# A change to a kernel

A Trainium2 kernel in raw Bass. Each change is traced through the code before it is run; then its result is given, and at the end why.

## The inputs

From the reference program:

~~~python
kernel_name = 'mk_gnn_resnorm_d4_gnn_r8_8be140'
~~~

The reference program's inputs, by name, type and shape:

~~~text
x: float32 [6250, 128]
src: int32 [106250]
dst: int32 [106250]
edge_attr_32: float32 [106250, 32]
edge_attr_50: float32 [106250, 50]
edge_weight: float32 [106250]
L0_gnn_Wq: float32 [8, 128, 16]
L0_gnn_bq: float32 [8, 16]
L0_gnn_Wk: float32 [8, 128, 16]
L0_gnn_bk: float32 [8, 16]
L0_gnn_Wv: float32 [8, 128, 16]
L0_gnn_bv: float32 [8, 16]
L0_gnn_We: float32 [8, 16]
L0_gnn_Wskip: float32 [8, 128, 16]
L0_gnn_bskip: float32 [8, 16]
L0_gnn_Wo: float32 [128, 128]
L0_gnn_bo: float32 [128]
L0_gnn_gamma: float32 [128]
L0_gnn_beta: float32 [128]
L1_gnn_W1: float32 [128, 288]
L1_gnn_b1: float32 [128]
L1_gnn_W2: float32 [128, 128]
L1_gnn_b2: float32 [128]
L1_gnn_Wu: float32 [128, 128]
L1_gnn_bu: float32 [128]
L1_gnn_gamma: float32 [128]
L1_gnn_beta: float32 [128]
L2_gnn_mlp_w0: float32 [128, 50]
L2_gnn_mlp_b0: float32 [128]
L2_gnn_mlp_w2: float32 [128, 128]
L2_gnn_mlp_b2: float32 [128]
L2_gnn_lin1_w: float32 [128, 128]
L2_gnn_lin2_w: float32 [128, 128]
L2_gnn_lin2_b: float32 [128]
L2_gnn_lin_w: float32 [128, 128]
L2_gnn_lin_b: float32 [128]
L3_gnn_W_in: float32 [128, 128]
L3_gnn_b_in: float32 [128]
L3_gnn_W_out: float32 [128, 128]
L3_gnn_b_out: float32 [128]
L3_gnn_w_ih: float32 [384, 256]
L3_gnn_w_hh: float32 [384, 128]
L3_gnn_b_ih: float32 [384]
L3_gnn_b_hh: float32 [384]
~~~

## The kernel

This version passes the check below. Parts that the changes do not touch are left out, as marked.

~~~python
from contextlib import ExitStack
import concourse.bass as bass
from concourse import mybir
F32 = mybir.dt.float32
I32 = mybir.dt.int32
BF16 = mybir.dt.bfloat16
ALU = mybir.AluOpType
ACT = mybir.ActivationFunctionType
AX_X = mybir.AxisListType.X
PE_ENGINE = mybir.EngineType.PE
DVE_ENGINE = mybir.EngineType.DVE
SP_ENGINE = mybir.EngineType.SP
P = 128
N = 6250
E = 106250
F = 128
H = 8
D = F // H
A1, A2 = 32, 50
NB = -(-N // P)
# ... lines 21 to 26 stand in the diff
CHUNK = -(-(E + P) // P)
EP = CHUNK * P
NOWHERE = 1 << 20
REV = F + 2
PIECE = 10
G = 4
JC = -(-TILES // P)
SQ = 8
SP_PARTS = TILES // SQ
SL = SQ * P
FAR = -1.0e30
LN_EPS = 1e-5
LOG2 = 0.6931471805599453
assert R == 4 and U == 4 and TILES % SQ == 0 and NB <= BATCHES // R - 1
C_EX, C_EW, C_CNT, C_END = F, F + H, F + 2 * H, F + 2 * H + 1
QW = F + H
BIASES, BIAS_N = {}, 0
for _name, _width in (("L0_bias4", 4 * F), ("L0_bo", F), ("L1_b1", F), ("L1_bu", F), ("L2_mlp_b2", F), ("L2_lin2_b", F), ("L2_lin_b", F)):
    BIASES[_name] = (BIAS_N, BIAS_N + _width)
    BIAS_N += _width
ACC0, ACC_N = 0, NT * C_END + 6
B1_0 = ACC_N
B1_N = 2 * H * SL - ACC_N
B2_0 = B1_0 + B1_N
B2_N = TILES * H
ARENA = B2_0 + B2_N
def at_least(eng, sem, value, tick):
    if isinstance(value, int):
        if value > 0:
            eng.wait_ge(sem, value)
        return
    eng.wait_ge(sem, value)
    eng.sem_inc(tick, 1)
def rounds(eng, count, ring, step, peeled=1):
    for k in range(count):
        step(k, k // ring, k % ring)
def staggered(eng, count, ring, parts, peeled=2):
    def step(k, i, r):
        for lag, part in parts:
            if isinstance(k, int) and not lag <= k < count + lag:
                continue
            at = k - lag
            part(at, at // ring if isinstance(k, int) else (i if r >= lag else i - 1), (r - lag) % ring)
    rounds(eng, count, ring, step, peeled)
    for k in range(count, count + max(lag for lag, part in parts)):
        step(k, k // ring, k % ring)
def bias(c, name):
    a, b = BIASES[name]
    return c.bias_rows[:, a:b]
class Core:
    def __init__(self, nc):
        self.nc, self.used, self.w = nc, [], {}
    def semaphore(self, name):
        self.used.append(self.nc.alloc_semaphore(name=name))
        return self.used[-1]
    def clear_semaphores(self):
        self.nc.clear_and_free_semaphores(self.used)
        self.nc.all_engine_barrier()
        self.used = []
def arena(c, start, shape, dtype=F32):
    n = 1
    for s in shape:
        n *= s
    words = n if dtype != BF16 else n // 2
    ap = c.arena[:, start:start + words]
    if dtype != F32:
        ap = ap.bitcast(dtype)
    if len(shape) == 2:
        return ap.rearrange("p (a b) -> p a b", b=shape[1])
    if len(shape) == 3:
        return ap.rearrange("p (a b c) -> p a b c", b=shape[1], c=shape[2])
    return ap
def wide(ap, n):
    return ap.unsqueeze(2).broadcast_to([ap.shape[0], ap.shape[1], n])
def over(ap, n):
    return ap.unsqueeze(1).broadcast_to([ap.shape[0], n, ap.shape[1]])
def stage_setup(nc, c, t):
    with ExitStack() as ctx:
        sem = lambda n: c.semaphore(n)
        loaded, base, ready, cleared = sem("su_loaded"), sem("su_base"), sem("su_ready"), sem("su_cleared")
# ... lines 107 to 164 left out
def stage_lists(nc, c, t):
    with ExitStack() as ctx:
        sem = lambda n: c.semaphore(n)
# ... lines 168 to 370 left out
def sweep(nc, c, name, sources, products, vector=None, scalar=None, store=None, beside=None):
    with ExitStack() as ctx:
        sem = lambda n: c.semaphore(name + n)
# ... lines 374 to 449 left out
def vector_scalar_stage(nc, c, name, steps):
    with ExitStack() as ctx:
        done = c.semaphore(name + "_done")
        block = ctx.enter_context(nc.Block())
        def run(eng, mine):
            for n, (who, step) in enumerate(steps):
                if who == mine:
                    if n:
                        eng.wait_ge(done, n)
                    step(eng).then_inc(done, 1)
        @block.vector
        def _(dve):
            run(dve, "v")
        @block.scalar
        def _(act):
            run(act, "s")
def piece_stage(nc, c, name, steps, beside=None):
    with ExitStack() as ctx:
        pieces = [slice(a, a + PIECE) for a in range(0, NT, PIECE)]
        done = [c.semaphore(f"{name}_done{j}") for j in range(len(pieces))]
        made = c.semaphore(name + "_made")
        block = ctx.enter_context(nc.Block())
        def run(eng, mine):
            for n, (who, step) in enumerate(steps):
                if who == mine:
                    for j, at in enumerate(pieces):
                        if n:
                            eng.wait_ge(done[j], n)
                        if who == "p":
                            eng.wait_ge(made, j + 1)
                        step(eng, at).then_inc(done[j], 1)
        @block.vector
        def _(dve):
            run(dve, "v")
        @block.scalar
        def _(act):
            run(act, "s")
        if beside:
            @block.gpsimd
            def _(pool):
                for at in pieces:
                    beside(pool, at).then_inc(made, 1)
                run(pool, "p")
def norm_steps(c, y, squares, small, to):
    s, r = small[:, 0, :], small[:, 1, :]
    return [
        ("v", lambda e, at: e.tensor_reduce(s[:, at], y[:, at, :], AX_X, ALU.add)),
        ("v", lambda e, at: e.tensor_scalar(s[:, at], s[:, at], 1.0 / F, None, ALU.mult)),
        ("v", lambda e, at: e.tensor_tensor(y[:, at, :], y[:, at, :], wide(s[:, at], F), ALU.subtract)),
        ("s", lambda e, at: e.activation(squares[:, at, :], y[:, at, :], ACT.Square)),
        ("v", lambda e, at: e.tensor_reduce(s[:, at], squares[:, at, :], AX_X, ALU.add)),
        ("v", lambda e, at: e.tensor_scalar(s[:, at], s[:, at], 1.0 / F, LN_EPS, ALU.mult, ALU.add)),
        ("s", lambda e, at: e.activation(r[:, at], s[:, at], ACT.Sqrt)),
        ("v", lambda e, at: e.reciprocal(s[:, at], r[:, at])),
        ("v", lambda e, at: e.tensor_tensor(to[:, at, :], y[:, at, :], wide(s[:, at], F), ALU.mult)),
    ]
def norm_stage(nc, c, name, y, squares, small, first=(), affine=None, plus=None):
    if affine is None:
        piece_stage(nc, c, name, list(first) + norm_steps(c, y, squares, small, c.x))
        return
    gamma, beta = affine
    piece_stage(nc, c, name, list(first) + norm_steps(c, y, squares, small, y) + [
        ("v", lambda e, at: e.tensor_tensor(y[:, at, :], y[:, at, :], over(gamma, PIECE), ALU.mult)),
        ("p", lambda e, at: e.tensor_tensor(y[:, at, :], y[:, at, :], plus[:, at, :], ALU.add)),
    ] + norm_steps(c, y, squares, small, c.x),
                beside=lambda pool, at: pool.tensor_tensor(plus[:, at, :], c.x[:, at, :], over(beta, PIECE), ALU.add))
def split_steps(full, parts):
    return [
        ("s", lambda e: e.activation(parts[0], full, ACT.Copy)),
        ("v", lambda e: e.tensor_tensor(full, full, parts[0], ALU.subtract)),
        ("s", lambda e: e.activation(parts[1], full, ACT.Copy)),
        ("v", lambda e: e.tensor_tensor(full, full, parts[1], ALU.subtract)),
        ("s", lambda e: e.activation(parts[2], full, ACT.Copy)),
    ]
def split_pieces(full, parts, rest=None):
    rest = full if rest is None else rest
    return [
        ("s", lambda e, at: e.activation(parts[0][:, at, :], full[:, at, :], ACT.Copy)),
        ("v", lambda e, at: e.tensor_tensor(rest[:, at, :], full[:, at, :], parts[0][:, at, :], ALU.subtract)),
        ("s", lambda e, at: e.activation(parts[1][:, at, :], rest[:, at, :], ACT.Copy)),
# ... lines 530 to 535 stand in the diff
        for sem, per in freed:
            if isinstance(sem, list):
                at_least(pool, sem[r], per * i, None)
# ... lines 539 to 544 stand in the diff
    return isinstance(k, int) and k == 0
def loaded_values(nc, row, k, engine, top):
    return nc.values_load_multi_w_load_instructions(
        row[:, bass.ds(k * U, U)], engines=(engine,), min_val=0, max_val=top,
        skip_runtime_bounds_check_because="the vector engine made them within these bounds")[1]
class Adds:
    def __init__(self, nc, dve, acc, buckets, psum, width, k, summed, added, tick):
        self.which = loaded_values(nc, buckets, k, DVE_ENGINE, NT - 1)
        self.dve, self.acc, self.psum, self.width, self.k, self.added, self.tick = dve, acc, psum, width, k, added, tick
        self.summed = summed
    def one(self, u):
        if u == 0:
            at_least(self.dve, self.summed, self.k + 1, self.tick)
        before = self.k * U + u
        if not isinstance(before, int) or before > 0:
            self.dve.wait_ge(self.added, before)
        to = self.acc[:, bass.ds(self.which[u], 1), 0:self.width].rearrange("p one f -> p (one f)")
        self.dve.tensor_tensor(to, to, self.psum[:, u, 0:self.width], ALU.add).then_inc(self.added, 1)
def between(make_adds, steps):
    adds = None
    for n in range(max(U, len(steps))):
        if n < len(steps):
            steps[n]()
        if n == 0 and make_adds:
            adds = make_adds()
        if adds and n < U:
            adds.one(n)
def load_local_rows(sp, c, rows, k, r, arrived):
    src = c.local_rows[bass.ds(k * U, U), :].rearrange("(one u) f -> one (u f)", one=1)
    sp.dma_start(rows[:, r, :], src.broadcast_to([P, U * P])).then_inc(arrived[r], 16)
def stage_attention_scores(nc, c):
    with ExitStack() as ctx:
        sem = lambda n: c.semaphore("at_" + n)
        sb = lambda n, s, d: ctx.enter_context(nc.sbuf_tensor("at_" + n, s, d))
        ring = sb("ring", [P, R, U, 2 * F], F32)
        rows, hot_t, prod, we = sb("rows", [P, R, U * P], BF16), sb("hot_t", [P, R, U, P], BF16), sb("prod", [P, 2, U, F], F32), sb("we", [P, 2, U, H], F32)
        rank, match = sb("rank", [P, CHUNK], F32), sb("match", [P, CHUNK], F32)
        pq = ctx.enter_context(nc.psum_tensor("at_pq", [P, 2, U, 256], F32))
        arrived, kept = [sem(f"arrived{r}") for r in range(R)], [sem(f"kept{r}") for r in range(R)]
        rows_in = [sem(f"rows{r}") for r in range(R)]
        hots, queried, producted, reduced, weighed, scored, ranked, tick = (
            sem(n) for n in ("hots", "queried", "producted", "reduced", "weighed", "scored", "ranked", "tick"))
        block = ctx.enter_context(nc.Block())
        @block.gpsimd
        def _(pool):
            gather_rows(pool, c, c.kv, ring, arrived, [(producted, 1), (kept, 16)])
        @block.sync
        def _(sp):
            def step(k, i, r):
                at_least(sp, hots, k - R + 1, tick)
                load_local_rows(sp, c, rows, k, r, rows_in)
                if not is_first(k):
                    keep(k - 1, i if r else i - 1, (r - 1) % R)
            def keep(k, i, r):
                at_least(sp, arrived[r], 16 * U * (i + 1), tick)
                sp.dma_start(c.values[bass.ds(k, 1), :, :, :].rearrange("one p u f -> p (one u) f"), ring[:, r, :, F:2 * F]).then_inc(kept[r], 16)
            rounds(sp, BATCHES, R, step)
            keep(BATCHES - 1, BATCHES // R - 1, R - 1)
            for r in range(R):
                sp.wait_ge(kept[r], 16 * BATCHES // R)
        @block.tensor
        def _(pe):
            def step(k, i, r):
                q = r % 2
                which = loaded_values(nc, c.bucket_d, k, PE_ENGINE, NT - 1)
                at_least(pe, hots, k + 1, tick)
                at_least(pe, weighed, k - 1, tick)
                at_least(pe, producted, k - 1, tick)
                for u in range(U):
                    for n, part in enumerate(c.query_parts):
                        ins = pe.matmul(pq[:, q, u, 0:QW], hot_t[:, r, u, :],
                                        part[:, bass.ds(which[u], 1), :].rearrange("p one f -> p (one f)"),
                                        start=(n == 0), stop=(n == 2))
                ins.then_inc(queried, 1)
            rounds(pe, BATCHES, R, step)
        @block.vector
        def _(dve):
            def one_hot(k, i, r):
                at_least(dve, rows_in[r], 16 * (i + 1), tick)
                at_least(dve, queried, k - R + 1, tick)
                dve.tensor_scalar(hot_t[:, r, :, :].rearrange("p u f -> p (u f)"), rows[:, r, :], c.part[:, 0:1], None, ALU.is_equal).then_inc(hots, 1)
            def products(k, i, r):
                q = r % 2
                at_least(dve, queried, k + 1, tick)
                at_least(dve, arrived[r], 16 * U * (i + 1), tick)
# ... lines 630 to 812 left out
def stage_attention_sums(nc, c):
    with ExitStack() as ctx:
        sem = lambda n: c.semaphore("as_" + n)
# ... lines 816 to 826 left out
        arrived = [sem(f"arrived{r}") for r in range(R)]
# ... lines 828 to 830 left out
        def _(pool):
# ... lines 832 to 835 left out
            def step(k, i, r):
                at_least(pool, arrived[r], 16 * (i + 1), tick)
# ... lines 838 to 843 left out
        def _(sp):
            sp.dma_start(c.slots.rearrange("(p n) -> p n", p=P), c.slot_of[:, :]).then_inc(kept, 16)
            def step(k, i, r):
                at_least(sp, messages, k - R + 1, tick)
                sp.dma_start(ring[:, r, :, :].rearrange("p u f -> p (u f)"), c.values[bass.ds(k, 1), :, :, :].rearrange("one p u f -> p (one u f)"))\
                    .then_inc(arrived[r], 16)
# ... lines 850 to 913 left out
def stage_edges(nc, c, name, table, acc, buckets, local, layer):
    with ExitStack() as ctx:
        sem = lambda n: c.semaphore(name + n)
# ... lines 917 to 921 left out
        arrived, attributes = [sem(f"arrived{r}") for r in range(R)], [sem(f"attributes{r}") for r in range(R)]
# ... lines 923 to 944 left out
        def _(pool):
            gather_rows(pool, c, table, ring, arrived, [(freed, 1)])
# ... lines 947 to 1021 left out
        def _(dve):
# ... lines 1023 to 1044 left out
            def message(k, i, r):
                q = r % 2
                if layer == 1:
                    at_least(dve, ready, k + 1, tick)
                    at_least(dve, arrived[r], 16 * U * (i + 1), tick)
                    at_least(dve, sent, k - 1, tick)
                    dve.tensor_tensor(tmp[:, q, :, :], ph[:, q, :, :], ring[:, r, :, :], ALU.add).then_inc(first, 1)
                if layer == 2:
                    at_least(dve, third, k + 1, tick)
                    at_least(dve, arrived[r], 16 * U * (i + 1), tick)
# ... lines 1055 to 1196 left out
              vector=lambda e, k, po: e.scalar_tensor_tensor(out=at_tile(mid, k), in0=b_both[:, :], scalar=c.count[:, bass.ds(k, 1)],
                                                             in1=po[:, 0:F], op0=ALU.mult, op1=ALU.add))
        norm_stage(nc, c, "norm1", y, mid, small,
                   first=[("v", lambda e, at: e.scalar_tensor_tensor(out=y[:, at, :], in0=mid[:, at, :], scalar=0.0, in1=c.x[:, at, :], op0=ALU.max, op1=ALU.add))],
                   affine=(c.w["gamma"][:, :], c.w["beta"][:, :]), plus=arena(c, ACC0, [NT, F]))
def filter_layer(nc, c, t, small):
    with ExitStack() as ctx:
        load_weights(nc, c, ctx, t, "l2", natural=[(n, "L2_" + n) for n in ("mlp_w0", "mlp_b0", "mlp_w2", "lin1", "lin2", "lin")])
        acc, h1, z = arena(c, ACC0, [NT, F]), arena(c, B1_0, [NT, F]), arena(c, B2_0, [NT, F])
        sweep(nc, c, "l2in", [(lambda k: at_tile(c.x, k), P)], [(0, c.w["lin1"][:, :], 0, F)],
              vector=lambda e, k, po: e.tensor_copy(at_tile(h1, k), po[:, 0:F]),
              scalar=[lambda e, k, po, ring: e.activation(ring[:, 0:F], po[:, 0:F], ACT.Copy)],
              store=lambda k: [(tile_rows(c.table3, k), 0, F)])
        stage_edges(nc, c, "e2_", c.table, acc, c.bucket_d, c.local_d, layer=2)
        vector_scalar_stage(nc, c, "l2sum", [("v", lambda e: e.tensor_tensor(h1, h1, acc, ALU.add))])
        sweep(nc, c, "l2mid", [(lambda k: at_tile(h1, k), P)], [(None, bias(c, "L2_lin2_b"), 0, F), (0, c.w["lin2"][:, :], 0, F)],
              vector=lambda e, k, po: e.tensor_copy(at_tile(z, k), po[:, 0:F]))
        piece_stage(nc, c, "l2soft", [
            ("v", lambda e, at: e.tensor_scalar(h1[:, at, :], z[:, at, :], 0.0, None, ALU.max)),
            ("s", lambda e, at: e.activation(z[:, at, :], z[:, at, :], ACT.Abs)),
            ("s", lambda e, at: e.activation(z[:, at, :], z[:, at, :], ACT.Exp, scale=-1.0)),
            ("s", lambda e, at: e.activation(z[:, at, :], z[:, at, :], ACT.Ln, bias=c.ones[:, 0:1])),
            ("v", lambda e, at: e.scalar_tensor_tensor(out=h1[:, at, :], in0=h1[:, at, :], scalar=-LOG2, in1=z[:, at, :], op0=ALU.add, op1=ALU.add)),
        ])
        sweep(nc, c, "l2out", [(lambda k: at_tile(h1, k), P)], [(None, bias(c, "L2_lin_b"), 0, F), (0, c.w["lin"][:, :], 0, F)],
              vector=lambda e, k, po: e.tensor_tensor(at_tile(z, k), po[:, 0:F], at_tile(c.x, k), ALU.add))
        norm_stage(nc, c, "norm2", z, h1, small)
def stage_rows_by_src(nc, c):
    with ExitStack() as ctx:
        sem = lambda n: c.semaphore("rs_" + n)
        sb = lambda n, s, d=F32: ctx.enter_context(nc.sbuf_tensor("rs_" + n, s, d))
        out = sb("out", [P, R, U, REV])
        rows, hot_t = sb("rows", [P, R, U * P], BF16), sb("hot_t", [P, R, U, P])
        ph = ctx.enter_context(nc.psum_tensor("rs_ph", [P, 2, U, F], F32))
        rows_in, scattered = [sem(f"rows{r}") for r in range(R)], [sem(f"scattered{r}") for r in range(R)]
        start, hots_t, ready, packed, tabled, tick = (sem(n) for n in ("start", "hots_t", "ready", "packed", "tabled", "tick"))
        PACKS = 2
        block = ctx.enter_context(nc.Block())
        @block.sync
        def _(sp):
            def step(k, i, r):
                at_least(sp, hots_t, k - R + 1, tick)
                load_local_rows(sp, c, rows, k, r, rows_in)
            sp.dma_start(c.table3.rearrange("t p f -> p t f"), c.x[:, :, :]).then_inc(tabled, 16)
            rounds(sp, BATCHES, R, step)
            sp.wait_ge(tabled, 16)
        @block.vector
        def _(dve):
            dve.memset(out[:, :, :, F:F + 1], 1.0).then_inc(start, 1)
            def step(k, i, r):
                at_least(dve, rows_in[r], 16 * (i + 1), tick)
                at_least(dve, ready, k - R + 1, tick)
                dve.tensor_scalar(hot_t[:, r, :, :].rearrange("p u f -> p (u f)"), rows[:, r, :], c.part[:, 0:1], None, ALU.is_equal).then_inc(hots_t, 1)
            rounds(dve, BATCHES, R, step)
        @block.tensor
        def _(pe):
            def step(k, i, r):
                q = r % 2
                which = loaded_values(nc, c.bucket_d, k, PE_ENGINE, NT - 1)
                at_least(pe, hots_t, k + 1, tick)
                at_least(pe, packed, PACKS * (k - 1), tick)
                for u in range(U):
                    ins = pe.matmul(ph[:, q, u, :], hot_t[:, r, u, :], c.x[:, bass.ds(which[u], 1), :].rearrange("p one f -> p (one f)"),
                                    start=True, stop=True)
                ins.then_inc(ready, 1)
            rounds(pe, BATCHES, R, step)
        @block.scalar
        def _(act):
            def step(k, i, r):
                at = bass.ds(k * U, U)
                at_least(act, scattered[r], 16 * U * i, tick)
                act.activation(out[:, r, :, F + 1], c.src_local[:, at], ACT.Copy).then_inc(packed, 1)
                at_least(act, ready, k + 1, tick)
                act.activation(out[:, r, :, 0:F], ph[:, r % 2, :, :], ACT.Copy).then_inc(packed, 1)
            act.wait_ge(start, 1)
            rounds(act, BATCHES, R, step)
        @block.gpsimd
        def _(pool):
            table = c.by_src.rearrange("b p u f -> (b p u) f")
            for k in range(BATCHES):
# ... lines 1277 to 1282 stand in the diff
            for r in range(R):
                pool.wait_ge(scattered[r], 16 * U * BATCHES // R)
def stage_both_ways(nc, c, fwd, rev):
    with ExitStack() as ctx:
        sem = lambda n: c.semaphore("bw_" + n)
        sb = lambda n, s, d=F32: ctx.enter_context(nc.sbuf_tensor("bw_" + n, s, d))
        ring, hot = [sb("ring_f", [P, R, U, F]), sb("ring_r", [P, R, U, REV])], [sb("hot_f", [P, R, U, P]), sb("hot_r", [P, R, U, P])]
        pa = [ctx.enter_context(nc.psum_tensor("bw_pa" + n, [P, 2, U, 256], F32)) for n in "fr"]
        start, tick = sem("start"), sem("tick")
        arrived = [[sem(f"arrived_{n}{r}") for r in range(R)] for n in "fr"]
        hots, summed, added = ([sem(f"{what}_{n}") for n in "fr"] for what in ("hots", "summed", "added"))
        accs, buckets = (fwd, rev), (c.bucket_d, c.bucket_s)
        block = ctx.enter_context(nc.Block())
        @block.gpsimd
        def _(pool):
            gather_rows(pool, c, c.table, ring[0], arrived[0], [(summed[0], 1)])
        @block.sync
        def _(sp):
            def step(k, i, r):
                at_least(sp, summed[1], k - R + 1, tick)
                sp.dma_start(ring[1][:, r, :, :].rearrange("p u f -> p (u f)"), c.by_src[bass.ds(k, 1), :, :, :].rearrange("one p u f -> p (one u f)"))\
                    .then_inc(arrived[1][r], 16)
            rounds(sp, BATCHES, R, step)
        @block.tensor
        def _(pe):
            def step(k, i, r):
                for way in (1, 0):
                    at_least(pe, hots[way], k + 1, tick)
                    if way == 0:
                        at_least(pe, arrived[0][r], 16 * U * (i + 1), tick)
                    at_least(pe, added[way], U * (k - 1), tick)
                    for u in range(U):
                        to, lhs = pa[way][:, r % 2, u, :], hot[way][:, r, u, :]
                        if way:
                            ins = pe.matmul(to[:, 0:F + 1], lhs, ring[1][:, r, u, 0:F + 1], start=True, stop=True)
                        else:
                            ins = pe.matmul(to[:, 0:F], lhs, ring[0][:, r, u, :], start=True, stop=True)
                    ins.then_inc(summed[way], 1)
            rounds(pe, BATCHES, R, step)
        @block.vector
        def _(dve):
            dve.memset(fwd, 0.0).then_inc(start, 1)
            dve.memset(rev, 0.0).then_inc(start, 1)
            dve.wait_ge(start, 2)
            def step(k, i, r):
                def one_hot(way):
                    at_least(dve, summed[way], k - R + 1, tick)
                    if way:
                        at_least(dve, arrived[1][r], 16 * (i + 1), tick)
                    inside = ring[1][:, r, :, F + 1] if way else c.local_d[:, bass.ds(k * U, U)]
                    dve.tensor_tensor(hot[way][:, r, :, :], over(c.j[:, 0:P], U), wide(inside, P), ALU.is_equal).then_inc(hots[way], 1)
                known = k if isinstance(k, int) else R
                if known < BATCHES:
                    one_hot(1)
                    one_hot(0)
                if known >= 2:
                    pair = [Adds(nc, dve, accs[way], buckets[way], pa[way][:, r % 2, :, :], F + way, k - 2, summed[way], added[way], tick)
                            for way in range(2)]
                    for u in range(U):
                        pair[1].one(u)
                        pair[0].one(u)
            rounds(dve, BATCHES, R, step)
            for k in (BATCHES, BATCHES + 1):
                step(k, k // R, k % R)
            for way in range(2):
                dve.wait_ge(added[way], BATCHES * U)
def gated_layer(nc, c, t, small, out):
    with ExitStack() as ctx:
        load_weights(nc, c, ctx, t, "l3", natural=[(n, "L3_" + n) for n in ("w_in", "w_out", "wih1", "wih2", "whh", "b_in_col", "b_out_col")],
                     rows=[("b_ih", "L3_b_ih"), ("b_hh", "L3_b_hh")])
        fwd, rev = arena(c, ACC0, [NT, F + 1]), arena(c, B1_0, [NT, F + 1])
        stage_rows_by_src(nc, c)
        stage_both_ways(nc, c, fwd, rev)
        p_in = ctx.enter_context(nc.sbuf_tensor("l3_p_in", [P, 3 * F], F32))
        p_out = ctx.enter_context(nc.sbuf_tensor("l3_p_out", [P, 3 * F], F32))
        gate_rows = ctx.enter_context(nc.sbuf_tensor("l3_gate_rows", [9, 4 * F], BF16))
        seen = ctx.enter_context(nc.sbuf_tensor("l3_seen", [P, NT, 9], F32))
        with ExitStack() as inner:
            made = c.semaphore("l3_made")
            took, kept = c.semaphore("l3_took"), c.semaphore("l3_kept")
# ... lines 1363 to 1423 left out
def stage_gates(nc, c, fwd, rev, seen, p_in, p_out, gate_rows, y):
    with ExitStack() as ctx:
        sem = lambda n: c.semaphore("ga_" + n)
# ... lines 1427 to 1526 left out
            c.before, c.previous = sb(early, "before", [P, P]), sb(early, "previous", [P, P])
# ... lines 1528 to 1575 left out
~~~

## The check

Each version is built for the chip and then run in the instruction-level simulator with its race detector on. The run must end, and the outputs must be finite and agree with the reference within bounds. A version can fail by a data race, a semaphore race, a deadlock, NaN or inf, wrong values, a read of memory that it has not written, or a refusal by the build. The simulator fills memory that was never written with NaN and refuses most reads of bytes that still belong to an earlier tile. The race detector takes semaphore waits and drains, with what follows from them, as order. Queue order serves between TensorE's matmuls and transposes, except in the row-tile case below; on another engine it does not order a compute instruction's write after an earlier compute instruction's read, whatever the distance. It also counts as data races, when nothing orders them, two engines on one PSUM bank and 32-partition quadrant, reads included; two matmuls from different row tiles of one tiling mode into one bank and quadrant; and two Pool instructions in which different Q7 cores both read or both write the same 16 partitions, the cores being counted from each operand's start partition. A wait on an engine's compute instruction covers its earlier compute instructions. Most reads of SBUF or PSUM bytes last written under another tensor's name are refused, padding included.

## Change 1, to the kernel above

~~~diff
--- before.py
+++ after.py
@@ -21,6 +21,7 @@
 NT = NB + 1
 U = 4
 R = 4
+IN_FLIGHT = 2
 TILES = -(-(E // P + NB) // (U * R)) * U * R
 BATCHES = TILES // U
 SLOTS = TILES * P
@@ -530,6 +531,10 @@
         ("v", lambda e, at: e.tensor_tensor(rest[:, at, :], rest[:, at, :], parts[1][:, at, :], ALU.subtract)),
         ("s", lambda e, at: e.activation(parts[2][:, at, :], rest[:, at, :], ACT.Copy)),
     ]
+def landed(pool, sems, tile):
+    if tile >= 0:
+        k = tile // U
+        pool.wait_ge(sems[k % R], 16 * (U * (k // R) + tile % U + 1))
 def gather_rows(pool, c, table, ring, arrived, freed):
     for k in range(BATCHES):
         i, r = k // R, k % R
@@ -539,6 +544,7 @@
             else:
                 at_least(pool, sem, per * (k - R + 1), None)
         for u in range(U):
+            landed(pool, arrived, k * U + u - IN_FLIGHT)
             index = c.gather_i[:, k * U + u:k * U + u + 1]
             pool.indirect_dma_start(ring[:, r, u, :], None, table, bass.IndirectOffsetOnAxis(index, 0)).then_inc(arrived[r], 16)
 def is_first(k):
@@ -1277,6 +1283,7 @@
                 r = k % R
                 pool.wait_ge(packed, PACKS * (k + 1))
                 for u in range(U):
+                    landed(pool, scattered, k * U + u - IN_FLIGHT)
                     place = c.key_i[:, k * U + u:k * U + u + 1]
                     pool.indirect_dma_start(table, bass.IndirectOffsetOnAxis(place, 0), out[:, r, u, :], None,
                                             bounds_check=SLOTS - 1, oob_is_err=False).then_inc(scattered[r], 16)
~~~

### Trace

1. The diff, hunk by hunk.
   - `IN_FLIGHT = 2` is a new constant.
   - `landed(pool, sems, tile)` is a new helper: for `tile >= 0`, Pool waits on `sems[k % R]` for `16 * (U * (k // R) + tile % U + 1)`.
   - `gather_rows` calls it on `arrived` before each indirect gather into `ring[:, r, u, :]`. Its printed users are the attention-scores, edges and both-ways stages.
   - `stage_rows_by_src` calls it on `scattered` before each indirect scatter into `table`. No buffer, bank or shape changes.

2. Sizes. `E // P` = 830 and `NB` = 49, so 879 / 16 rounds up to 55, giving `TILES` = 880 and `BATCHES` = 220. Each ring slot serves 55 batches. The highest value on `arrived[r]` is 16 * 4 * 55 = 3520, which equals the final `16 * U * BATCHES // R` used for `scattered[r]`. The new waits never ask for more than this.

3. Are the targets counted correctly?
   - Batch 0, u=0 and u=1: tiles -2 and -1, so no wait.
   - Batch 0, u=2: tile 0, wait `arrived[0] >= 16`.
   - Batch 0, u=3: tile 1, wait `arrived[0] >= 32`.
   - Batch 1, u=0: tile 2, wait `arrived[0] >= 48`. Batch 1, u=1: tile 3, wait `arrived[0] >= 64`.
   - Batch 100, u=2: tile 400, k=100, r=0, wait `16 * (4 * 25 + 1)` = 1616. Before that batch the slot held 25 * 64 = 1600.
   - Batch 219, u=3: tile 877, r=3, wait `16 * (4 * 54 + 2)` = 3488.
   As totals in tile order these numbers match.

4. Can a new wait hang? Every DMA it counts has been issued earlier by the same Pool loop: tile n-2 precedes tile n. Their increments depend on no later Pool instruction. The wait for tile 0 at u=2 has two issued DMAs worth 32, above the required 16. The deadlock suspicion closes on the order `landed(...)`, then `indirect_dma_start(...)`, with n-2 < n.

5. Can increments other than the intended tile's meet the wait? At batch 0, u=2, Pool has issued tile 0 and tile 1 with nothing between them but `landed(pool, arrived, -1)`, which returns without a wait. Both carry `.then_inc(arrived[r], 16)` with r = 0, so both increment `arrived[0]`. The wait is `arrived[0] >= 16`. Tile 1's sixteen increments alone meet it, or a mixture of both tiles' increments. The Trainium skill's DMA page says two DMAs are not ordered, even through the same engine and queue, and that with two in flight on one semaphore an intermediate multiple of 16 can pass before the earlier one has landed. The value 16 therefore does not identify tile 0.

6. Does something else order the pair? The `freed` waits stand before the inner loop and are zero for batch 0; in any batch they concern an older use of the slot, not tile 0 against tile 1 of the batch. Nothing closes it. The same holds at u=3: the wait for 32 needs two DMAs' worth, while tiles 0, 1 and 2 have been issued. At batch 1, u=0 the wait for 48 has tiles 0 to 3 issued. Only the wait for 64 at batch 1, u=1 takes every increment issued on `arrived[0]`, and so is unambiguous.

7. Did the earlier code hold such a wait? The printed consumers wait for whole batches, `16 * U * (i + 1)`. At 64, all four gathers of the slot's batch must have completed. Batch 4 on slot 0 is issued after waits such as `producted` at 1, in `[(producted, 1), (kept, 16)]`; `products` waits on `arrived[r]` for the full batch, so no batch 4 increment can fill in for batch 0. The partial thresholds are new.

8. Is data damaged? Pool reads nothing of `ring`, and the consumers keep their whole-batch waits, so the gathered values remain covered. The premature wait only loosens the throttle. No wrong value follows, but the semaphore wait itself is still ambiguous.

9. The scatter. Tiles 0 and 1 both raise `scattered[0]` by 16, and u=2 waits for 16: the same ambiguity. ScalarE's reuse wait `16 * U * i` and the closing `16 * U * BATCHES // R` are full counts. `key_i` and `out` accesses are unchanged, and `wait_ge` on Pool is a legal instruction with integer operands. No space is added.

10. Weighing. Counts, progress and data coverage hold. The fault is in the partial-count waits, met first in the first `gather_rows` at batch 0, u=2: `arrived[0] >= 16` with two unordered DMAs in flight on that semaphore. It stands in the structure on every schedule where the two overlap, which nothing prevents. The forecast is a semaphore race; the remaining doubt is whether the detector treats Pool-queue completions as ordered.

Verdict before the run: it fails with a semaphore race (chance of passing: 12 in 100).

### Result

The version failed with a semaphore race.

~~~text
SemaphoreRace: Pool (I-1908) waits for semaphore $137 at_arrived0 >= 16, which can be met by Pool (I-1902) (incremented it to 16) and also by Pool (I-1905) (incremented it to 32): on hardware the wait may pass after either.
~~~

## Trying a fix

Steps 5 and 6 found it: I-1902 and I-1905 are the gathers of tiles 0 and 1 on `at_arrived0`, and Pool's wait for 16 is `landed` at u=2. The scatter of step 9 shares the helper. A repair must count every DMA issued on the semaphore.

~~~diff
--- before.py
+++ after.py
@@ -533,5 +533,6 @@
     ]
 def landed(pool, sems, tile):
-    if tile >= 0:
+    if tile >= 0 and tile % IN_FLIGHT == 0:
+        tile += IN_FLIGHT - 1
         k = tile // U
         pool.wait_ge(sems[k % R], 16 * (U * (k // R) + tile % U + 1))
~~~

Pool now waits before even tiles only, for both tiles of the pair before: 32 at u=2, and 64 on the previous slot's semaphore at the next u=0. Every increment issued there is counted, and later ones follow the wait. At most two DMAs stay in flight, for gathers and scatters alike. Each counted DMA is already issued, so no deadlock arises. A fault in left-out lines is the remaining risk. Chance of passing: 94 in 100.

The patched version passed the check.

The run confirms that the pairwise waits pass the check; it did not try gathers and scatters apart, and the patched version was not run on a chip. The patch cures the fault. It gives up the sliding window: an even tile now waits for both tiles of the pair before. "A repair must count every DMA issued on the semaphore" is too strong: an increment may stay uncounted when it is ordered after the wait, or after the increments that the wait counts. A semaphore for each tile in flight would serve too, since the other tile's DMA could not then supply the count. "At most two DMAs" holds for Pool's own DMAs in `gather_rows` and in the scatter of `stage_rows_by_src`, and "32" and "64" are the first round's values.

## Why change 1 failed

A wait for a count names a DMA only if no other DMA that is unordered with it can supply the count. The Trainium skill's DMA page supports this: two DMAs are not ordered even on one queue, and two in flight on one semaphore can fill each other's count. Before the change Pool made no such wait, and the printed waits on `arrived` asked for whole batches.

On a chip the wait could pass early, but only the limit on DMAs in flight loosens. The kernel before the change had no such wait and passed, and its other waits are untouched, so no data rests on it. That follows from the code; not run.

The trace in hindsight. The forecast was right, and step 5 decided it; the message names exactly its pair. The numbers recount: 880 tiles, 220 batches, 1616 at tile 400, 3488 at tile 877, and 64 as the first unambiguous value of the failing version. Step 8's claim about all consumers, and step 7's on what `producted` follows, rest partly on left-out lines. The result settles the doubt in step 10 for this wait: the detector does not take the increments of these two Pool-queue DMAs on `at_arrived0` as ordered. The scatter ambiguity of step 9 was not reported, since the run stopped earlier; the patched version mends it through the shared helper.

To carry over. When a change adds a wait on a semaphore shared by several DMAs, check that every increment it does not count is ordered after the wait, or after the increments it counts. Where DMAs in flight on the semaphore are unordered with each other, a multiple of 16 below their full total does not identify which of them landed.
